# A change to a kernel

A Trainium2 kernel in raw Bass. Each change is traced through the code before it is run; then its result is given, and at the end why.

## The inputs

The reference program's inputs, by name, type and shape:

~~~text
L0_attn_x: float32 [8, 512, 128]
L0_attn_W_qkv: float32 [3072, 128]
L0_attn_b_qkv: float32 [3072]
L0_attn_W_o: float32 [128, 1024]
L0_attn_b_o: float32 [128]
L0_ffn_gate_w: float32 [8, 128]
L0_ffn_w_up: float32 [8, 256, 128]
L0_ffn_w_down: float32 [8, 128, 256]
L0_ffn_expert_bias: float32 [8]
L1_attn_Wq: float32 [128, 128]
L1_attn_Wk: float32 [128, 128]
L1_attn_Wv: float32 [128, 128]
L1_ffn_w_gate: float32 [352, 128]
L1_ffn_w_up: float32 [352, 128]
L1_ffn_w_down: float32 [128, 352]
~~~

## The kernel

This version passes the check below. Parts that the changes do not touch are left out, as marked.

~~~python
from contextlib import ExitStack
import concourse.bass as bass
from concourse import mybir
ALU = mybir.AluOpType
ACT = mybir.ActivationFunctionType
AX = mybir.AxisListType.X
F32 = mybir.dt.float32
F32R = mybir.dt.float32r
BF16 = mybir.dt.bfloat16
I32 = mybir.dt.int32
P = 128
def macaron_kernel(nc, x_in, W_qkv, b_qkv, W_o, b_o, gate_w, w_up, w_down, expert_bias,
                   Wq, Wk, Wv, f_gate, f_up, f_down, out, stages=("moe0", "attn0", "moe1", "ffn0", "attn1", "ffn1")):
    NB, S, D = x_in.shape
    TPB = S // P
    NPAIR = NB // 2
    NE, HID, _ = w_up.shape
    CPE = HID // P
    CH = NE * CPE
    NPR = b_qkv.shape[0] // 3 // P
    DH = P // 2
    HD = NPR * P
    F = f_gate.shape[0]
    FT = -(-F // P)
# ... lines 25 to 31 left out
    with ctx:
        def sb(name, shape, dt=F32):
            return ctx.enter_context(nc.sbuf_tensor(name, shape, dt))
        def psum(name, shape, dt=F32):
# ... lines 36 to 38 left out
        def sems(prefix, names):
            return {n: sem(f"{prefix}_{n}") for n in names.split()}
        bank = [psum(f"bank{i}", [P, 512]) for i in range(8)]
        x = sb("x_res", [P, NB * TPB, D])
        ident = sb("ident", [P, P])
        ident_bf = sb("ident_bf", [P, P], BF16)
        upT_hi = sb("upT_hi", [P, CH, P], F32R)
        upT_lo = sb("upT_lo", [P, CH, P], F32R)
        downT = sb("downT", [P, CH, D])
        gateT_hi = sb("gateT_hi", [P, NE], F32R)
        gateT_lo = sb("gateT_lo", [P, NE], F32R)
        ebias = sb("ebias", [P, NE])
        tri = sb("tri", [P, NE, NE])
        pick = sb("pick", [3 * NE, NE, P], BF16)
# ... lines 53 to 55 left out
        bqk = sb("bqk", [P, NPR, 3])
        bv = sb("bv", [P, HD])
        woT = sb("woT", [P, NPR, D])
        bo = sb("bo", [P, 1])
        fgT = sb("fgT", [P, F])
        fuT = sb("fuT", [P, F])
        fdT = sb("fdT", [P, FT, D])
# ... lines 63 to 72 left out
        stage = carve((2 * CH + 1 + 3 * NPR + NPR) * P).rearrange("p (t d) -> p t d", d=P)
        fstage = carve(3 * FT * P)
        fs_v, fs_e = carve(3 * FT * P), carve(3 * FT * P)
# ... lines 76 to 79 left out
        f_x, f_xv, f_xe = carve(S), carve(S), carve(S)
        f_sg = [carve(F) for _ in range(2)]
        f_h = [carve(F) for _ in range(2)]
        f_v = [carve(F) for _ in range(2)]
        f_e = [carve(F) for _ in range(2)]
        f_q = [carve(FT * P) for _ in range(2)]
        f_xT = [carve(S), sb("f_xT1", [P, S])[:, :]]
        f_qT = [carve(FT * P).rearrange("p (c t) -> p c t", c=FT) for _ in range(2)]
        a_q = [carve(S) for _ in range(2)]
        a_k = [carve(S) for _ in range(2)]
        a_v = [carve(S).rearrange("p (t d) -> p t d", d=D) for _ in range(2)]
        a_p = [carve(S) for _ in range(2)]
        a_pT = [carve(S).rearrange("p (t d) -> p t d", d=D) for _ in range(2)]
        a_y = [carve(S) for _ in range(2)]
        NBK = 3 * FT * P // BLK
        bmax = [sb(f"bmax{i}", [P, NBK]) for i in range(2)]
        bscale = [sb(f"bscale{i}", [P, NBK]) for i in range(2)]
        bnudged = [sb(f"bnudged{i}", [P, NBK]) for i in range(2)]
        binv = [sb(f"binv{i}", [P, NBK]) for i in range(2)]
        xmax = sb("xmax", [P, S // BLK])
        xscale = sb("xscale", [P, S // BLK])
        xnudged = sb("xnudged", [P, S // BLK])
        xinv = sb("xinv", [P, S // BLK])
# ... lines 103 to 106 left out
        q_hi = [sb(f"q_hi{i}", [P, S], F32R) for i in range(2)]
        q_lo = [sb(f"q_lo{i}", [P, S], F32R) for i in range(2)]
        k_hi = [sb(f"k_hi{i}", [P, S], F32R) for i in range(2)]
        k_lo = [sb(f"k_lo{i}", [P, S], F32R) for i in range(2)]
# ... lines 111 to 114 left out
        zT = [sb(f"zT{i}", [P, S]) for i in range(2)]
# ... lines 116 to 120 left out
        yT_hi = [sb(f"yT_hi{i}", [P, S], F32R) for i in range(2)]
        yT_lo = [sb(f"yT_lo{i}", [P, S], F32R) for i in range(2)]
        exp_l = sb("exp_l", [P, TPB, NE])
        den = sb("den", [P, TPB, NE])
        score = sb("score", [P, TPB, NE])
        biased = sb("biased", [P, TPB, NE])
        beats = sb("beats", [P, TPB, NE, NE])
        ties = sb("ties", [P, TPB, NE, NE])
        rank = sb("rank", [P, TPB, NE])
        wsel = sb("wsel", [P, TPB, NE])
        wrest = sb("wrest", [P, TPB, NE])
        w3 = sb("w3", [P, TPB, 3, NE], BF16)
        w3T = [sb(f"w3T{i}", [3 * NE, S], BF16) for i in range(2)]
        wb = [sb(f"wb{i}", [P, S]) for i in range(2)]
        tbuf = [sb(f"tbuf{i}", [P, S]) for i in range(3)]
# ... lines 136 to 143 stand in the diff
            "moe": "stat dch pch rstd yn yT hi lo logit expl pden srec pool redu rank w3 w3Tp w3T u t h d bc wb acc oT outT",
            "attn0": "dch stat pch rstd yn yT hi lo vp misc pq pk hiq hik loq lok s max exp inv vs z zc o oT outT",
            "ffn": "dch stat pch rstd yn yT xq xT g sg u hc0 hc1 hq hT hTc o acc pad",
            "attn1": "dch stat pch rstd yn yT yc pq qc pk kc pv vc s m max exp inv pt ptc o acc",
        }
        M = {}
        own = {}
        for name in stages:
            kind = name if name in kinds else name[:-1]
            if kind not in own:
                own[kind] = [sems(kind, kinds[kind]), 0]
# ... lines 155 to 179 stand in the diff
            blocks = y.shape[1] // BLK
            yb, vb, eb, qb = (t.rearrange("p (b k) -> p b k", k=BLK) for t in (y, val, exp, q))
            wide = [P, blocks, BLK]
            over = lambda t: t[:, 0:blocks].rearrange("p (b a) -> p b a", a=1).broadcast_to(wide)
            MAGIC = 1.5 * 2.0 ** 22
            return [
                lambda: vec.tensor_reduce(mx[:, 0:blocks], yb, AX, ALU.max, apply_absolute_value=True),
                lambda: vec.tensor_scalar(sc[:, 0:blocks], mx[:, 0:blocks], 1.0 / 6.0, 1e-12, ALU.mult, ALU.max),
                lambda: vec.tensor_scalar(nud[:, 0:blocks], sc[:, 0:blocks], 1.0 + 2.0 ** -21, None, ALU.mult),
                lambda: vec.reciprocal(inv[:, 0:blocks], nud[:, 0:blocks]),
                lambda: pool.tensor_tensor(vb, yb, over(inv), ALU.mult),
                lambda: vec.tensor_scalar(exp.bitcast(I32), val.bitcast(I32), 0x7F800000, None, ALU.bitwise_and),
                lambda: vec.tensor_scalar(exp, exp, 1.0, None, ALU.max),
                lambda: vec.scalar_tensor_tensor(val, exp, MAGIC, val, ALU.mult, ALU.add),
                lambda: vec.scalar_tensor_tensor(val, exp, -MAGIC, val, ALU.mult, ALU.add),
                lambda: pool.tensor_tensor(qb, vb, over(sc), ALU.mult),
            ]
# ... lines 197 to 218 stand in the diff
            for w, src in enumerate((Wq, Wk, Wv)):
                sp.dma_start(wqk1[:, w, :], src).then_inc(load["w1"], 16)
        def setup_gpsimd(pool):
            pool.memset(ident[:, :], 0.0).then_inc(setup["id_zero"], 1)
            pool.memset(tri[:, :, :], 1.0).then_inc(setup["id_zero"], 1)
            pool.memset(pick[:, :, :], 0.0).then_inc(setup["id_zero"], 1)
            pool.memset(mask_kq[:, :], 0.0).then_inc(setup["id_zero"], 1)
            pool.memset(mask_qk[:, :], 0.0).then_inc(setup["id_zero"], 1)
            pool.memset(minus_half[:, :], -0.5).then_inc(setup["consts"], 1)
            pool.wait_ge(setup["id_zero"], 5)
            pool.affine_select(out=ident[:, :], in_=ident[:, :], compare_op=ALU.not_equal, fill=1.0,
                               base=0, pattern=[[-1, P]], channel_multiplier=1).then_inc(setup["id"], 1)
            pool.affine_select(out=tri[:, :, :], in_=tri[:, :, :], compare_op=ALU.is_gt, fill=0.0,
                               base=0, pattern=[[1, NE], [-1, NE]], channel_multiplier=0).then_inc(setup["tri"], 1)
            pool.affine_select(out=mask_kq[:, :], in_=mask_kq[:, :], compare_op=ALU.is_ge, fill=NEG,
                               base=0, pattern=[[1, P]], channel_multiplier=-1).then_inc(setup["mask"], 1)
            pool.affine_select(out=mask_qk[:, :], in_=mask_qk[:, :], compare_op=ALU.is_ge, fill=NEG,
                               base=0, pattern=[[-1, P]], channel_multiplier=1).then_inc(setup["mask"], 1)
            for k in range(3):
                if k:
                    pool.wait_ge(setup["pick"], k)
                pool.affine_select(out=pick[:, :, :], in_=pick[:, :, :], compare_op=ALU.not_equal, fill=1.0,
# ... lines 241 to 310 stand in the diff
            for t in range(TPB):
                dve.wait_ge(s["dch"], T.of(links, n, t + 1))
                if t == 0:
                    dve.wait_ge(s["rstd"], T.of(1, n))
# ... lines 315 to 317 left out
        def ln_norm(dve, s, T, n):
            dve.wait_ge(s["rstd"], T.of(1, n + 1))
            dve.wait_ge(s["yT"], T.of(1, n))
            for t in range(TPB):
                nc.vector.tensor_scalar(yn[:, t, :], x[:, T.tile(n, t), :], mv[:, t, 0:1], rstd[:, t:t + 1],
                                        ALU.subtract, ALU.mult).then_inc(s["yn"], 1)
        def ln_rstd(pool, s, T, n, rms=False):
            links = 6 if rms else 1
            k = 0
            def link(ins):
                nonlocal k
                k += 1
                ins.then_inc(s["pch"], 1)
# ... lines 331 to 345 left out
        G = 2 * CH
# ... lines 347 to 359 left out
        def moe_vector(dve, name):
            s, base = M[name]
            LINKS = 8
            def prep_lo(T, n):
                dve.wait_ge(s["hi"], T.at(2, n + 1))
                nc.vector.tensor_tensor(yT_lo[n % 2][:, :], bank[7][:, :], yT_hi[n % 2][:, :].bitcast(F32),
                                        ALU.subtract).then_inc(s["lo"], 1)
            def prep_sigmoid(T, n):
# ... lines 368 to 370 left out
            def prep_rank(T, n):
                dve.wait_ge(s["pool"], T.at(2, n + 1))
                base = n * LINKS + TPB
                bi = biased[:, :, :].rearrange("p t (a e) -> p t a e", a=1).broadcast_to([P, TPB, NE, NE])
                bj = biased[:, :, :].rearrange("p t (e a) -> p t e a", a=1).broadcast_to([P, TPB, NE, NE])
                tr = tri[:, :, :].rearrange("p (a j) i -> p a j i", a=1).broadcast_to([P, TPB, NE, NE])
# ... lines 377 to 379 left out
                nc.vector.tensor_tensor(ties[:, :, :, :], ties[:, :, :, :], tr, ALU.mult).then_inc(s["dch"], 1)
# ... lines 381 to 385 left out
            def chunk(T, g):
                dve.wait_ge(s["u"], T.at(G, g + 1))
                dve.wait_ge(s["wb"], T.at(2 * NE, g // CPE + 1))
                dve.wait_ge(s["h"], T.at(G, max(0, g - 2)))
# ... lines 390 to 397 left out
            def body(T, last):
                for g in range(G):
                    for n, o in ((1, 0), (2, CH)):
# ... lines 401 to 406 left out
                        if g == o + 6:
                            prep_lo(T, n)
                        if g == o + 9:
                            prep_sigmoid(T, n)
# ... lines 411 to 424 stand in the diff
        def moe_gpsimd(pool, name):
            s, base = M[name]
            STEPS = 6
            def prep(T, n):
                k = 0
                def link(ins):
                    nonlocal k
                    k += 1
                    ins.then_inc(s["w3"], 1)
# ... lines 434 to 441 left out
                eb = ebias[:, :].rearrange("p (a e) -> p a e", a=1).broadcast_to([P, TPB, NE])
# ... lines 443 to 450 left out
                link(nc.gpsimd.tensor_tensor(wrest[:, :, :], wsel[:, :, :], w3[:, :, 0, :], ALU.subtract))
                alone(pool)
                link(nc.gpsimd.tensor_copy(w3[:, :, 1, :], wrest[:, :, :]))
                link(nc.gpsimd.tensor_tensor(wsel[:, :, :], wrest[:, :, :], w3[:, :, 1, :], ALU.subtract))
                alone(pool)
                nc.gpsimd.tensor_copy(w3[:, :, 2, :], wsel[:, :, :]).then_inc(s["rank"], 1)
                assert k == STEPS
            def body(T, last):
# ... lines 459 to 465 stand in the diff
            s, base = M[name]
            def prep_hi(T, n):
                act.wait_ge(s["yT"], T.at(2, n + 1))
                act.wait_ge(s["u"], T.at(G, max(0, (n - 1) * CH)))
                nc.scalar.activation(yT_hi[n % 2][:, :], bank[7][:, :], ACT.Copy).then_inc(s["hi"], 1)
            def prep_exp(T, n):
                act.wait_ge(s["logit"], T.at(2, n + 1))
                act.wait_ge(s["pden"], T.at(2, n))
                nc.scalar.activation(exp_l[:, :, :], bank[7][:, 0:TPB * NE], ACT.Exp, scale=-1.0).then_inc(s["expl"], 1)
            def prep_w3T(T, n):
                act.wait_ge(s["w3Tp"], T.at(2, n + 1))
                act.wait_ge(s["bc"], T.at(2 * NE, max(0, (n - 1) * NE)))
                nc.scalar.activation(w3T[n % 2][:, :], bank[7][0:3 * NE, 0:S // 2].bitcast(BF16), ACT.Copy).then_inc(s["w3T"], 1)
            def bcast(T, e):
                act.wait_ge(s["bc"], T.at(2 * NE, e + 1))
                act.wait_ge(s["t"], T.at(G, max(0, CPE * (e - 1))))
                nc.scalar.activation(wb[e % 2][:, :], bank[5][:, :], ACT.Copy).then_inc(s["wb"], 1)
            def square(T, g):
                act.wait_ge(s["t"], T.at(G, g + 1))
                act.wait_ge(s["d"], T.at(G, max(0, g - 2)))
                nc.scalar.activation(hbuf[g % 3][:, :], tbuf[g % 3][:, :], ACT.Square).then_inc(s["h"], 1)
            def evac(T, n):
                act.wait_ge(s["d"], T.at(G, (n + 1) * CH))
                act.wait_ge(s["outT"], T.at(2, n))
                nc.scalar.activation(oT[:, :], bank[3 + n][:, :], ACT.Copy, scale=0.5).then_inc(s["oT"], 1)
            def body(T, last):
                bcast(T, 0)
                for g in range(G):
                    for n, o in ((1, 0), (2, CH)):
                        if n == 2 and last:
                            continue
                        if g == o + 5:
                            prep_hi(T, n)
                        if g == o + 8:
                            prep_exp(T, n)
                        if g == o + 13:
                            prep_w3T(T, n)
                    if g % CPE == CPE - 1 and g + 1 < G:
                        bcast(T, (g + 1) // CPE)
# ... lines 505 to 513 stand in the diff
            s, base = M[name]
            def prep_transpose(T, n):
                pe.wait_ge(s["yn"], T.at(2 * TPB, (n + 1) * TPB))
                pe.wait_ge(s["w3T"], T.at(2, n))
                for t in range(TPB):
                    last = nc.tensor.transpose(bank[7][:, t * P:(t + 1) * P], yn[:, t, :], ident[:, :])
                last.then_inc(s["yT"], 1)
            def prep_logits(T, n):
                pe.wait_ge(s["lo"], T.at(2, n + 1))
                for t in range(TPB):
                    o = bank[7][:, t * NE:(t + 1) * NE]
                    ts = slice(t * P, (t + 1) * P)
                    nc.tensor.matmul(o, yT_hi[n % 2][:, ts], gateT_hi[:, :], start=True, stop=False)
                    nc.tensor.matmul(o, yT_hi[n % 2][:, ts], gateT_lo[:, :], start=False, stop=False)
                    last = nc.tensor.matmul(o, yT_lo[n % 2][:, ts], gateT_hi[:, :], start=False, stop=True)
                last.then_inc(s["logit"], 1)
            def prep_w3(T, n):
                pe.wait_ge(s["rank"], T.at(2, n + 1))
                pe.wait_ge(s["expl"], T.at(2, n + 1))
                dst = bank[7][0:3 * NE, 0:S // 2].bitcast(BF16)
                for t in range(TPB):
                    last = nc.tensor.transpose(dst[:, t * P:(t + 1) * P], w3[:, t, :, :].rearrange("p a e -> p (a e)"),
                                               ident_bf[:, :])
                last.then_inc(s["w3Tp"], 1)
            def bcast(T, e):
                if e % NE == 0:
                    pe.wait_ge(s["w3T"], T.at(2, e // NE + 1))
                pe.wait_ge(s["wb"], T.at(2 * NE, e))
                nc.tensor.matmul(bank[5][:, :], pick[:, e % NE, :], w3T[e // NE % 2][:, :], start=True, stop=True)\
                    .then_inc(s["bc"], 1)
            def up(T, g):
                n, c = g // CH, g % CH
                if c == 0:
                    pe.wait_ge(s["lo"], T.at(2, n + 1))
                pe.wait_ge(s["t"], T.at(G, max(0, g - 2)))
                o = bank[g % 3][:, :]
                nc.tensor.matmul(o, upT_hi[:, c, :], yT_hi[n][:, :], start=True, stop=False)
                nc.tensor.matmul(o, upT_hi[:, c, :], yT_lo[n][:, :], start=False, stop=False)
                nc.tensor.matmul(o, upT_lo[:, c, :], yT_hi[n][:, :], start=False, stop=True).then_inc(s["u"], 1)
            def down(T, g):
                n, c = g // CH, g % CH
                pe.wait_ge(s["h"], T.at(G, g + 1))
                if c == 0:
                    pe.wait_ge(s["oT"], T.at(2, 0))
                nc.tensor.matmul(bank[3 + n][:, :], downT[:, c, :], hbuf[g % 3][:, :], start=c == 0, stop=c == CH - 1)\
                    .then_inc(s["d"], 1)
            def out_transpose(T, n):
                pe.wait_ge(s["oT"], T.at(2, n + 1))
                pe.wait_ge(s["acc"], T.at(2, n))
                for t in range(TPB):
                    last = nc.tensor.transpose(bank[6][:, t * P:(t + 1) * P], oT[:, t * P:(t + 1) * P], ident[:, :])
                last.then_inc(s["outT"], 1)
            def body(T, last):
                bcast(T, 0)
                for g in range(G):
                    for n, o in ((1, 0), (2, CH)):
                        if n == 2 and last:
                            continue
                        if g == o + 4:
                            prep_transpose(T, n)
                        if g == o + 7:
                            prep_logits(T, n)
                        if g == o + 12:
                            prep_w3(T, n)
                    up(T, g)
                    if g % CPE == CPE - 1 and g + 1 < G:
                        bcast(T, (g + 1) // CPE)
                    if g >= 2:
# ... lines 582 to 593 stand in the diff
            body(Turn(0, batches, base), True, False)
            with eng.Fori(1, n - 1) as i:
                body(Turn(i, batches, base), False, False)
            body(Turn(n - 1, batches, base), False, True)
        def active(jj, count, first, last):
            return (jj >= 0 or not first) and jj < count
        def before(k, first):
            return max(0, k) if first else k
        G0 = 2 * NPR
# ... lines 603 to 606 left out
        def attn0_tensor(pe):
            s = M["attn0"]
            def transposes(T, n, use):
                pe.wait_ge(s["yn"], T.of(TPB, n + 1))
                pe.wait_ge(s["misc"], use)
                for t in range(TPB):
                    last = nc.tensor.transpose(bank[7][:, t * P:(t + 1) * P], yn[:, t, :], ident[:, :])
                last.then_inc(s["yT"], 1)
            def v_group(T, n, j, use):
                t, half = j % TPB, j // TPB
                if j == 0:
                    pe.wait_ge(s["lo"], T.of(1, n + 1))
                pe.wait_ge(s["misc"], use)
                ts, hs = slice(t * P, (t + 1) * P), slice(half * S, (half + 1) * S)
# ... lines 621 to 624 left out
            def project(T, g, c):
                n, p = g // NPR, g % NPR
                if p == 0 and c == 0:
                    pe.wait_ge(s["lo"], T.of(1, n + 1))
                pe.wait_ge(s["lok" if c else "loq"], T.at(G0, g))
                ws = slice(p * P, (p + 1) * P)
# ... lines 631 to 635 left out
            def scores(T, g, m, first):
# ... lines 637 to 642 left out
                rows, ks, qs = slice(h * DH, (h + 1) * DH), slice(kt * P, (kt + 1) * P), slice(kt * P, S)
                o = bank[c % 3][:, 0:S - kt * P]
                kh, kl, qh, ql = (t[g % 2][rows, u] for t, u in ((k_hi, ks), (k_lo, ks), (q_hi, qs), (q_lo, qs)))
# ... lines 646 to 649 left out
            def attend(T, g, kt):
# ... lines 651 to 654 left out
                for h in range(2):
                    last = nc.tensor.matmul(bank[5][h * DH:(h + 1) * DH, kt * P:S], vscaled[g % 2][:, 2 * kt + h, :],
# ... lines 657 to 659 left out
            def output(T, g):
                p = g % NPR
                pe.wait_ge(s["zc"], T.at(G0, g + 1))
                if p == 0:
                    pe.wait_ge(s["oT"], T.at(2, g // NPR))
                nc.tensor.matmul(bank[6][:, :], woT[:, p, :], zT[g % 2][:, :], start=p == 0, stop=p == NPR - 1)\
                    .then_inc(s["o"], 1)
            def out_transpose(T, n, use, split):
                pe.wait_ge(s["oT"], T.at(2, n + 1))
                pe.wait_ge(s["misc"], use)
                pe.wait_ge(s["lo"], T.at(2, split))
                for t in range(TPB):
                    last = nc.tensor.transpose(bank[7][:, t * P:(t + 1) * P], oT[:, t * P:(t + 1) * P], ident[:, :])
                last.then_inc(s["outT"], 1)
            def body(T, first, last_turn):
# ... lines 675 to 679 left out
                for g in range(G0):
                    for m in range(T0):
# ... lines 682 to 686 left out
                        if m == 1 and g == NPR + 1 and not last_turn:
                            transposes(T, 2, misc(0))
                        if m == 1 and g == NPR + 2:
# ... lines 690 to 698 left out
                        if m in (3, 6) and NPR + 3 <= g < NPR + 3 + VG // 2 and not last_turn:
                            v_group(T, 2, 2 * (g - NPR - 3) + m // 6, misc())
                        if m >= T0 - TPB and (g >= 1 or not first):
                            attend(T, g - 1, m - (T0 - TPB))
                if last_turn:
                    output(T, G0 - 2)
                    for kt in range(TPB):
                        attend(T, G0 - 1, kt)
                    output(T, G0 - 1)
# ... lines 708 to 713 stand in the diff
            project(Turn(0), 0, 0)
            project(Turn(0), 0, 1)
            steps(pe, 2, body)
        def attn0_vector(dve):
            s = M["attn0"]
            def split_y(T, n):
                dve.wait_ge(s["hi"], T.of(1, n + 1))
                nc.vector.tensor_tensor(yT_lo[n % 2][:, :], bank[7][:, :], yT_hi[n % 2][:, :].bitcast(F32), ALU.subtract)\
                    .then_inc(s["lo"], 1)
            def v_bias(T, n, j):
                t, half = j % TPB, j // TPB
                dve.wait_ge(s["vp"], T.of(VG, n, j + 1))
                if j == 0:
                    dve.wait_ge(s["vs"], T.at(G0, max(0, (n - 1) * NPR)))
                nc.vector.tensor_tensor(v[n % 2][:, t, half * S:(half + 1) * S], bank[7][:, :],
                                        bv[:, half * S:(half + 1) * S], ALU.add).then_inc(s["misc"], 1)
            def split(T, g, c):
                dve.wait_ge(s["hik" if c else "hiq"], T.at(G0, g + 1))
                hi, lo = (k_hi, k_lo) if c else (q_hi, q_lo)
                nc.vector.scalar_tensor_tensor(lo[g % 2][:, :], bank[3 + c][:, :], bqk[:, g % NPR, c:c + 1],
                                               hi[g % 2][:, :].bitcast(F32), ALU.add, ALU.subtract)\
                    .then_inc(s["lok" if c else "loq"], 1)
            def tile_max(T, g, m):
                c = T0 * g + m
                dve.wait_ge(s["s"], T.at(T0 * G0, c + 1))
                nc.vector.tensor_reduce(nmax[g % 2][:, m:m + 1], bank[c % 3][:, 0:S - m // 2 * P], AX, ALU.max, negate=True)\
# ... lines 740 to 748 left out
            def body(T, first, last_turn):
                for g in range(G0):
                    for m in range(T0):
                        tile_max(T, g, m)
                        if m == 1:
# ... lines 754 to 757 left out
                            if g == NPR and not last_turn:
# ... lines 759 to 761 left out
                        if m == 5 and g == NPR and not last_turn:
# ... lines 763 to 765 left out
                        if m == 3 and g == NPR + 1 and not last_turn:
                            split_y(T, 2)
                        if m == 3 and g == NPR + 2:
# ... lines 769 to 771 left out
                        if m == 3 and (g + 1 < G0 or not last_turn):
                            split(T, g + 1, 0)
                        if m == 5 and (g + 1 < G0 or not last_turn):
                            split(T, g + 1, 1)
                        if m in (4, 7) and 3 <= g < 3 + VG // 2:
                            v_bias(T, 1, 2 * (g - 3) + m // 7)
                        if m in (4, 7) and NPR + 3 <= g < NPR + 3 + VG // 2 and not last_turn:
                            v_bias(T, 2, 2 * (g - NPR - 3) + m // 7)
                if last_turn:
                    inverse(T, G0 - 1)
                    add_out(T, 1)
# ... lines 783 to 788 stand in the diff
            split(Turn(0), 0, 0)
            split(Turn(0), 0, 1)
            steps(dve, 2, body)
            dve.wait_ge(s["misc"], NB * (1 + VG))
            nc.vector.engine_nop().then_inc(done["attn0"], 1)
        def attn0_scalar(act):
            s = M["attn0"]
            def round_y(T, n):
                act.wait_ge(s["yT"], T.of(1, n + 1))
                act.wait_ge(s["pk"], T.at(G0, max(0, (n - 1) * NPR)))
                nc.scalar.activation(yT_hi[n % 2][:, :], bank[7][:, :], ACT.Copy).then_inc(s["hi"], 1)
            def rounded(T, g, c):
                act.wait_ge(s["pk" if c else "pq"], T.at(G0, g + 1))
                hi = k_hi if c else q_hi
                nc.scalar.activation(hi[g % 2][:, :], bank[3 + c][:, :], ACT.Identity, bias=bqk[:, g % NPR, c:c + 1])\
                    .then_inc(s["hik" if c else "hiq"], 1)
            def exponent(T, g, m, first):
# ... lines 806 to 809 left out
                nc.scalar.activation(prob[g % 2][:, h, ROWS[kt]:ROWS[kt + 1]], bank[c % 3][:, 0:S - kt * P], ACT.Exp,
                                     bias=nmax[g % 2][:, m:m + 1], accum_out=sums[g % 2][:, m:m + 1]).then_inc(s["exp"], 1)
            def copy_z(T, g, first):
                act.wait_ge(s["z"], T.at(G0, g + 1))
                act.wait_ge(s["o"], T.at(G0, before(g - 1, first)))
                nc.scalar.activation(zT[g % 2][:, :], bank[5][:, :], ACT.Copy).then_inc(s["zc"], 1)
            def evac(T, n):
                act.wait_ge(s["o"], T.at(G0, (n + 1) * NPR))
                act.wait_ge(s["outT"], T.at(2, n))
                nc.scalar.activation(oT[:, :], bank[6][:, :], ACT.Identity, bias=bo[:, :]).then_inc(s["oT"], 1)
            def body(T, first, last_turn):
                for g in range(G0):
                    for m in range(T0):
# ... lines 823 to 827 left out
                        if m == 2 and g == NPR + 1 and not last_turn:
# ... lines 829 to 833 left out
                        if m == 5 and g == NPR + 1:
# ... lines 835 to 841 left out
            act.wait_ge(after("attn0"), 1)
# ... lines 843 to 845 left out
            steps(act, 2, body)
        def attn0_gpsimd(pool):
            s = M["attn0"]
            def scale_v(T, g, first):
                pool.wait_ge(s["inv"], T.at(G0, g + 1))
                if g % NPR == 0:
                    pool.wait_ge(s["misc"], T.at(MISC, 2 * VG if g else VG if first else VG - 1))
                vp = v[g // NPR][:, :, g % NPR * P:(g % NPR + 1) * P].rearrange("p t (h d) -> p t h d", d=DH)
                ri = rinv[g % 2][:, :].rearrange("p (t h a) -> p t h a", h=2, a=1).broadcast_to([P, TPB, 2, DH])
# ... lines 855 to 865 left out
            pool.wait_ge(after("attn0"), 1)
# ... lines 867 to 883 left out
        def ffn_vector(dve, name):
            s, base = M[name]
            def x_step(T, n, k):
                if k:
                    dve.wait_ge(s["xq"], T.of(QSTEPS, n, k))
# ... lines 889 to 926 left out
            dve.wait_ge(after(name), 1)
            for b in range(2):
                nc.vector.memset(f_q[b][:, F:FT * P], 0.0).then_inc(s["pad"], 1)
# ... lines 930 to 936 left out
            nc.vector.engine_nop().then_inc(done[name], 1)
        def ffn_gpsimd(pool, name):
            s, base = M[name]
            def x_part(T, n, k):
                pool.wait_ge(s["xq"], T.of(QSTEPS, n, k))
# ... lines 942 to 961 left out
            pool.wait_ge(after(name), 1)
# ... lines 963 to 967 left out
        def ffn_scalar(act, name):
            s, base = M[name]
            def copy_x(T, n):
                act.wait_ge(s["yT"], T.of(1, n + 1))
                act.wait_ge(s["u"], T.at(JF, max(0, (n - 1) * TPB)))
                nc.scalar.activation(f_xT[n % 2], bank[7][:, :], ACT.Copy).then_inc(s["xT"], 1)
            def silu(T, j, first):
# ... lines 975 to 977 left out
                nc.scalar.activation(f_sg[j % 2], bank[j % 2][:, 0:F], ACT.Silu).then_inc(s["sg"], 1)
# ... lines 979 to 994 left out
            act.wait_ge(after(name), 1)
            copy_x(Turn(0, 2, base), 0)
            steps(act, 2, body, base)
        def ffn_tensor(pe, name):
            s, base = M[name]
            def transpose_x(T, n):
                pe.wait_ge(s["xq"], T.of(QSTEPS, n + 1))
# ... lines 1002 to 1005 left out
            def gate_up(T, j, first):
# ... lines 1007 to 1009 left out
                xt = f_xT[j // TPB][:, j % TPB * P:(j % TPB + 1) * P]
                if j >= 2 or not first:
                    pe.wait_ge(s["sg"], T.at(JF, j - 1))
                nc.tensor.matmul(bank[b][:, 0:F], xt, fgT[:, :], start=True, stop=True).then_inc(s["g"], 1)
                if j >= 2 or not first:
                    pe.wait_ge(s[f"hc{b}"], chain_at(T, j - 2, 1))
                nc.tensor.matmul(bank[2 + b][:, 0:F], xt, fuT[:, :], start=True, stop=True).then_inc(s["u"], 1)
# ... lines 1017 to 1022 left out
            def down(T, j, first):
# ... lines 1024 to 1042 left out
            pe.wait_ge(after(name), 1)
            pe.wait_ge(s["pad"], 2 * (base // NPAIR + 1))
# ... lines 1045 to 1047 left out
        def attn1_tensor(pe):
# ... lines 1049 to 1113 left out
            pe.wait_ge(after("attn1"), 1)
# ... lines 1115 to 1119 left out
        def attn1_vector(dve):
# ... lines 1121 to 1158 left out
            dve.wait_ge(after("attn1"), 1)
# ... lines 1160 to 1163 left out
            steps(dve, 2, body)
            dve.wait_ge(s["acc"], NB * TPB)
            nc.vector.engine_nop().then_inc(done["attn1"], 1)
        def attn1_scalar(act):
            s = M["attn1"]
            def copy_y(T, n):
                act.wait_ge(s["yT"], T.of(1, n + 1))
                nc.scalar.activation(a_y[n % 2], bank[7][:, :], ACT.Copy).then_inc(s["yc"], 1)
            def copy_q(T, n):
                act.wait_ge(s["pq"], T.of(1, n + 1))
                nc.scalar.activation(a_q[n % 2], bank[5][:, :], ACT.Copy).then_inc(s["qc"], 1)
            def exponent(T, j, first):
# ... lines 1176 to 1181 left out
                nc.scalar.activation(a_p[b][:, 0:w], bank[b][:, 0:w], ACT.Exp, scale=SCALE, bias=a_max[b][:, 1:2],
                                     accum_out=a_sum[b][:, :]).then_inc(s["exp"], 1)
            def copy_p(T, j, first):
# ... lines 1185 to 1188 left out
                nc.scalar.activation(a_pT[j % 2][:, 0:w, :], bank[2 + j % 2][:, 0:w * P].rearrange("p (t d) -> p t d", d=P),
                                     ACT.Copy).then_inc(s["ptc"], 1)
# ... lines 1191 to 1202 left out
            act.wait_ge(after("attn1"), 1)
            copy_y(Turn(0), 0)
            copy_q(Turn(0), 0)
            steps(act, 2, body)
        def attn1_gpsimd(pool):
# ... lines 1208 to 1211 left out
                    ln_rstd(pool, s, T, 2)
            pool.wait_ge(after("attn1"), 1)
            ln_rstd(pool, s, Turn(0), 0)
            steps(pool, 2, body)
        block = ctx.enter_context(nc.Block())
# ... lines 1217 to 1223 stand in the diff
        @block.gpsimd
        def _(pool):
            setup_gpsimd(pool)
            for name in stages:
                if name.startswith("moe"):
                    moe_gpsimd(pool, name)
                if name == "attn0":
                    attn0_gpsimd(pool)
                if name.startswith("ffn"):
                    ffn_gpsimd(pool, name)
                if name == "attn1":
# ... lines 1235 to 1241 stand in the diff
                if name == "attn0":
                    attn0_scalar(act)
                if name.startswith("ffn"):
                    ffn_scalar(act, name)
                if name == "attn1":
# ... lines 1247 to 1253 stand in the diff
                if name == "attn0":
                    attn0_vector(dve)
                if name.startswith("ffn"):
                    ffn_vector(dve, name)
                if name == "attn1":
# ... lines 1259 to 1265 stand in the diff
                if name == "attn0":
                    attn0_tensor(pe)
                if name.startswith("ffn"):
                    ffn_tensor(pe, name)
                if name == "attn1":
# ... lines 1271 to 1275 left out
def kernel(**inputs):
# ... lines 1277 to 1282 left out
    for name in _INS:
        a = _np.ascontiguousarray(inputs[name])
        arrays[f"in_{name}_dram"] = a
        args.append(nc.dram_tensor(f"in_{name}_dram", a.shape, _mybir.dt.from_np(a.dtype), kind="ExternalInput").ap())
    for i, (shape, dtype) in enumerate(_OUTS):
        dt = _mybir.dt.from_np(_np.dtype(dtype))
        args.append(nc.dram_tensor(f"out_{i}_dram", shape, dt, kind="ExternalOutput").ap())
# ... lines 1290 to 1293 left out
~~~

## The check

Each version is built for the chip and then run in the instruction-level simulator with its race detector on. The run must end, and the outputs must be finite and agree with the reference within bounds. A version can fail by a data race, a semaphore race, a deadlock, NaN or inf, wrong values, a read of memory that it has not written, or a refusal by the build. The simulator fills memory that was never written with NaN and refuses most reads of bytes that still belong to an earlier tile.

## Change 1, to the kernel above

~~~diff
--- before.py
+++ after.py
@@ -136,8 +136,8 @@
         hbuf = [sb(f"hbuf{i}", [P, S]) for i in range(3)]
         oT = sb("oT", [P, S])
         load = sems("load", "x up down gate bias qkv wo f w1")
-        setup = sems("setup", "id_zero id consts tri pick mask tr hi done pad fq bv bvc")
-        done = sems("done", " ".join(["setup"] + list(stages)))
+        setup = sems("setup", "id_zero id consts tri pick mask tr hi lo pad fq bv bvc")
+        done = sems("done", " ".join(stages))
         stored = sem("stored")
         passed = sem("passed")
         kinds = {
@@ -155,25 +155,31 @@
             M[name] = own[kind][0] if name in kinds else tuple(own[kind])
             own[kind][1] += NPAIR
         def after(name):
-            i = stages.index(name)
-            return done[stages[i - 1]] if i else done["setup"]
+            return done[stages[stages.index(name) - 1]]
         def alone(eng):
             eng.sem_inc(passed, 1)
-        def setup_groups():
-            for g in range(CH // 4):
-                yield [stage[:, 4 * g + k, :] for k in range(4)], upT_hi[:, 4 * g:4 * g + 4, :], upT_lo[:, 4 * g:4 * g + 4, :], load["up"]
-            for g in range(CH // 4):
-                yield [stage[:, CH + 4 * g + k, :] for k in range(4)], downT[:, 4 * g:4 * g + 4, :], None, load["down"]
-            yield [stage[0:NE, 2 * CH, :]], gateT_hi[:, :], gateT_lo[:, :], load["gate"]
+        def weight_groups():
             flat_hi, flat_lo = (w[:, :, :].rearrange("p c n -> p (c n)") for w in (qkvT_hi, qkvT_lo))
-            for g in range(3 * NPR // 4):
-                cols = slice(g * S, (g + 1) * S)
-                yield [stage[:, Q0 + 4 * g + k, :] for k in range(4)], flat_hi[:, cols], flat_lo[:, cols], load["qkv"]
-            for g in range(NPR // 4):
-                yield [stage[:, O0 + 4 * g + k, :] for k in range(4)], woT[:, 4 * g:4 * g + 4, :], None, load["wo"]
-            for w, dst in enumerate((fgT[:, :], fuT[:, :])):
-                yield [fstage[0:min(P, F - t * P), (w * FT + t) * P:(w * FT + t + 1) * P] for t in range(FT)], dst, None, None
-            yield [fstage[:, (2 * FT + t) * P:(2 * FT + t + 1) * P] for t in range(FT)], fdT[:, :, :], None, None
+            router = [([stage[0:NE, 2 * CH, :]], gateT_hi[:, :], gateT_lo[:, :], load["gate"], 16)]
+            up = [([stage[:, 4 * g + k, :] for k in range(4)], upT_hi[:, 4 * g:4 * g + 4, :], upT_lo[:, 4 * g:4 * g + 4, :],
+                   load["up"], 16) for g in range(CH // 4)]
+            down = [([stage[:, CH + 4 * g + k, :] for k in range(4)], downT[:, 4 * g:4 * g + 4, :], None, load["down"], 16)
+                    for g in range(CH // 4)]
+            qkv = [([stage[:, Q0 + 4 * g + k, :] for k in range(4)], flat_hi[:, g * S:(g + 1) * S], flat_lo[:, g * S:(g + 1) * S],
+                    load["qkv"], 48) for g in range(3 * NPR // 4)]
+            wo = [([stage[:, O0 + 4 * g + k, :] for k in range(4)], woT[:, 4 * g:4 * g + 4, :], None, load["wo"], 16)
+                  for g in range(NPR // 4)]
+            fp4 = [([fstage[0:min(P, F - t * P), (w * FT + t) * P:(w * FT + t + 1) * P] for t in range(FT)], dst, None,
+                    setup["fq"], QSTEPS) for w, dst in enumerate((fgT[:, :], fuT[:, :]))]
+            fp4 += [([fstage[:, (2 * FT + t) * P:(2 * FT + t + 1) * P] for t in range(FT)], fdT[:, :, :], None,
+                     setup["fq"], QSTEPS)]
+            return router + up, down, qkv + wo, fp4
+        QSTEPS = 10
+        PARTS = [len(part) for part in ([0] * (1 + CH // 4), [0] * (CH // 4), [0] * NPR, [0] * 3)]
+        def numbered(part):
+            n0 = sum(PARTS[:part])
+            return [(n0 + i, bank[7] if part == 3 else bank[(n0 + i) % 4], group)
+                    for i, group in enumerate(weight_groups()[part])]
         Q0 = 2 * CH + 1
         O0 = Q0 + 3 * NPR
         def quant_steps(vec, pool, y, val, exp, q, mx, sc, nud, inv):
@@ -197,22 +203,22 @@
         def setup_sync(sp):
             xt = x_in.rearrange("b (t p) d -> p (b t) d", p=P)
             sp.dma_start(x[:, 0:TPB, :], xt[:, 0:TPB, :]).then_inc(load["x"], 16)
+            sp.dma_start(stage[0:NE, 2 * CH, :], gate_w).then_inc(load["gate"], 16)
             sp.dma_start(stage[:, 0:CH, :], w_up.rearrange("e (c p) d -> p (e c) d", p=P)).then_inc(load["up"], 16)
+            sp.dma_start(ebias[:, :], expert_bias.rearrange("(a e) -> a e", a=1).broadcast_to([P, NE])).then_inc(load["bias"], 16)
             sp.dma_start(stage[:, CH:2 * CH, :].rearrange("p (e c) h -> p e (c h)", c=CPE),
                          w_down.rearrange("e p h -> p e h")).then_inc(load["down"], 16)
-            sp.dma_start(stage[0:NE, 2 * CH, :], gate_w).then_inc(load["gate"], 16)
-            sp.dma_start(ebias[:, :], expert_bias.rearrange("(a e) -> a e", a=1).broadcast_to([P, NE])).then_inc(load["bias"], 16)
             wq = W_qkv.rearrange("(p r c) m -> c r p m", r=P, c=3)
             for c in range(3):
                 sp.dma_start(stage[:, Q0 + c * NPR:Q0 + (c + 1) * NPR, :], wq[c]).then_inc(load["qkv"], 16)
             sp.dma_start(stage[:, O0:O0 + NPR, :].rearrange("p t d -> p (t d)"), W_o).then_inc(load["wo"], 16)
+            sp.dma_start(x[:, TPB:, :], xt[:, TPB:, :]).then_inc(load["x"], 16)
             for w, src in enumerate((f_gate, f_up)):
                 for t in range(FT):
                     rows = min(P, F - t * P)
                     sp.dma_start(fstage[0:rows, (w * FT + t) * P:(w * FT + t + 1) * P], src[t * P:t * P + rows, :])\
                       .then_inc(load["f"], 16)
             sp.dma_start(fstage[:, 2 * FT * P:2 * FT * P + F], f_down).then_inc(load["f"], 16)
-            sp.dma_start(x[:, TPB:, :], xt[:, TPB:, :]).then_inc(load["x"], 16)
             with nc.allow_non_contiguous_dma("a few hundred biases"):
                 sp.dma_start(bqk[:, :, :], b_qkv.rearrange("(p r c) -> r p c", r=P, c=3)).then_inc(load["w1"], 16)
                 sp.dma_start(bo[:, :], b_o.rearrange("(d a) -> d a", a=1)).then_inc(load["w1"], 16)
@@ -241,70 +247,44 @@
                                    base=-k * NE, pattern=[[-1, NE], [0, P]], channel_multiplier=1).then_inc(setup["pick"], 1)
             pool.wait_ge(setup["id"], 1)
             pool.tensor_copy(ident_bf[:, :], ident[:, :]).then_inc(setup["id"], 1)
-        def setup_tensor(pe):
-            pe.wait_ge(setup["id"], 2)
-            for n, (tiles, hi, lo, loaded) in enumerate(setup_groups()):
-                if loaded is None:
-                    pe.wait_ge(setup["fq"], QSTEPS)
-                else:
-                    pe.wait_ge(loaded, 48 if loaded is load["qkv"] else 16)
-                if n >= 4:
-                    pe.wait_ge(setup["hi"], n - 3)
-                    pe.wait_ge(setup["done"], n - 3)
+        def weights_tensor(pe, part):
+            for n, b, (tiles, hi, lo, ready, count) in numbered(part):
+                pe.wait_ge(ready, count)
+                back = 1 if part == 3 else 4
+                if n >= back:
+                    pe.wait_ge(setup["hi"], n - back + 1)
+                    pe.wait_ge(setup["lo"], n - back + 1)
                 for k, tile in enumerate(tiles):
                     rows = tile.shape[0]
-                    last = nc.tensor.transpose(bank[n % 4][:, k * P:k * P + rows], tile, ident[0:rows, 0:rows])
+                    last = nc.tensor.transpose(b[:, k * P:k * P + rows], tile, ident[0:rows, 0:rows])
                 last.then_inc(setup["tr"], 1)
-            pe.wait_ge(load["w1"], 16 * 5)
-            for p in range(NPR):
-                last = nc.tensor.matmul(bank[4 + p // 4][:, p % 4 * P:(p % 4 + 1) * P], bqk[:, p, 2:3].broadcast_to([P, P]),
-                                        ident[:, :], start=p % 4 == 0, stop=p % 4 == 3, skip_group_check=True)
-            last.then_inc(setup["bv"], 1)
-        QSTEPS = 10
-        def setup_scalar(act):
-            for n, (tiles, hi, lo, loaded) in enumerate(setup_groups()):
+        def weights_scalar(act, part):
+            for n, b, (tiles, hi, lo, ready, count) in numbered(part):
                 act.wait_ge(setup["tr"], n + 1)
                 width = sum(t.shape[0] for t in tiles)
-                src = bank[n % 4][:, 0:width]
+                nc.scalar.activation(hi, b[:, 0:width], ACT.Copy).then_inc(setup["hi"], 1)
+        def weights_vector(dve, part):
+            for n, b, (tiles, hi, lo, ready, count) in numbered(part):
+                dve.wait_ge(setup["hi"], n + 1)
+                width = sum(t.shape[0] for t in tiles)
                 if lo is not None:
-                    nc.scalar.activation(hi, src, ACT.Copy).then_inc(setup["hi"], 1)
+                    ins = nc.vector.tensor_tensor(lo, b[:, 0:width], hi.bitcast(F32), ALU.subtract)
                 else:
-                    nc.scalar.activation(hi, src, ACT.Copy).then_inc(setup["hi"], 1)
-        def setup_vector(dve):
+                    ins = nc.vector.engine_nop()
+                ins.then_inc(setup["lo"], 1)
+        def pad_vector(dve):
             rest = F - (FT - 1) * P
             nc.vector.memset(fstage[rest:P, (FT - 1) * P:FT * P], 0.0).then_inc(setup["pad"], 1)
             nc.vector.memset(fstage[rest:P, (2 * FT - 1) * P:2 * FT * P], 0.0).then_inc(setup["pad"], 1)
             nc.vector.memset(fstage[:, 2 * FT * P + F:3 * FT * P], 0.0).then_inc(setup["pad"], 1)
-            dve.wait_ge(load["bias"], 16)
-            groups = list(setup_groups())
-            split = [n for n, g in enumerate(groups) if g[2] is not None]
-            for n, (tiles, hi, lo, loaded) in enumerate(groups):
-                if n == split[-1] + 1:
-                    dve.wait_ge(load["f"], 16 * (2 * FT + 1))
-                    dve.wait_ge(setup["pad"], 3)
-                    steps = quant_steps(nc.vector, nc.vector, fstage, fs_v, fs_e, fstage, bmax[0], bscale[0], bnudged[0], binv[0])
-                    assert len(steps) == QSTEPS
-                    for k, step in enumerate(steps):
-                        step().then_inc(setup["fq"], 1)
-                        dve.wait_ge(setup["fq"], k + 1)
-                dve.wait_ge(setup["hi"], n + 1)
-                width = sum(t.shape[0] for t in tiles)
-                if lo is not None:
-                    ins = nc.vector.tensor_tensor(lo, bank[n % 4][:, 0:width], hi.bitcast(F32), ALU.subtract)
-                else:
-                    ins = nc.vector.engine_nop()
-                ins.then_inc(setup["done"], 1)
-            dve.wait_ge(setup["bv"], 1)
-            for h in range(NPR // 4):
-                nc.vector.tensor_copy(bv[:, h * S:(h + 1) * S], bank[4 + h][:, :]).then_inc(setup["bvc"], 1)
-            dve.wait_ge(setup["bvc"], NPR // 4)
-            dve.wait_ge(setup["done"], n + 1)
-            dve.wait_ge(load["x"], 32)
-            dve.wait_ge(setup["tri"], 1)
-            dve.wait_ge(setup["mask"], 2)
-            dve.wait_ge(setup["pick"], 3)
-            dve.wait_ge(setup["consts"], 1)
-            nc.vector.engine_nop().then_inc(done["setup"], 1)
+        def quantise_vector(dve, k):
+            if k == 0:
+                dve.wait_ge(load["f"], 16 * (2 * FT + 1))
+                dve.wait_ge(setup["pad"], 3)
+            else:
+                dve.wait_ge(setup["fq"], k)
+            quant_steps(nc.vector, nc.vector, fstage, fs_v, fs_e, fstage, bmax[0], bscale[0], bnudged[0], binv[0])[k]()\
+                .then_inc(setup["fq"], 1)
         def ln_stats(dve, s, T, n, links):
             for t in range(TPB):
                 nc.vector.bn_stats(st6[:, t, :], x[:, T.tile(n, t), :]).then_inc(s["dch"], 1)
@@ -411,14 +391,27 @@
                         if g == o + 11:
                             prep_rank(T, n)
                     chunk(T, g)
+                    if name == stages[0] and last and 3 <= g < 3 + 2 * QSTEPS and g % 2:
+                        quantise_vector(dve, (g - 3) // 2)
                     if g == CH + 4:
                         add_out(T, 0)
+                if name == stages[0] and last:
+                    weights_vector(dve, 3)
                 add_out(T, 1)
-            dve.wait_ge(after(name), 1)
+            if name == stages[0]:
+                dve.wait_ge(load["x"], 16)
+            else:
+                dve.wait_ge(after(name), 1)
             ln_stats(dve, s, Turn(0, 2, base), 0, LINKS)
             ln_norm(dve, s, Turn(0, 2, base), 0)
-            for step in (prep_lo, prep_sigmoid, prep_rank):
+            for part, step in enumerate((prep_lo, prep_sigmoid, prep_rank)):
+                if name == stages[0]:
+                    weights_vector(dve, part)
+                    if part == 2:
+                        dve.wait_ge(setup["tri"], 1)
                 step(Turn(0, 2, base), 0)
+            if name == stages[0]:
+                dve.wait_ge(load["x"], 32)
             turns(dve, body, base)
             dve.wait_ge(s["acc"], Turn(NPAIR, 2, base).of(1, 0))
             nc.vector.engine_nop().then_inc(done[name], 1)
@@ -459,7 +452,11 @@
                 prep(T, 1)
                 if not last:
                     prep(T, 2)
-            pool.wait_ge(after(name), 1)
+            if name == stages[0]:
+                pool.wait_ge(setup["consts"], 1)
+                pool.wait_ge(load["bias"], 16)
+            else:
+                pool.wait_ge(after(name), 1)
             prep(Turn(0, 2, base), 0)
             turns(pool, body, base)
         def moe_scalar(act, name):
@@ -505,9 +502,14 @@
                     square(T, g)
                     if g == CH + 2:
                         evac(T, 0)
+                    if name == stages[0] and last and g == G - 4:
+                        weights_scalar(act, 3)
                 evac(T, 1)
-            act.wait_ge(after(name), 1)
-            for step in (prep_hi, prep_exp, prep_w3T):
+            if name != stages[0]:
+                act.wait_ge(after(name), 1)
+            for part, step in enumerate((prep_hi, prep_exp, prep_w3T)):
+                if name == stages[0]:
+                    weights_scalar(act, part)
                 step(Turn(0, 2, base), 0)
             turns(act, body, base)
         def moe_tensor(pe, name):
@@ -582,12 +584,22 @@
                         down(T, g - 2)
                     if g == CH + 3:
                         out_transpose(T, 0)
+                    if name == stages[0] and last and g == G - 4:
+                        weights_tensor(pe, 3)
                 down(T, G - 2)
                 down(T, G - 1)
                 out_transpose(T, 1)
-            pe.wait_ge(after(name), 1)
-            for step in (prep_transpose, prep_logits, prep_w3):
+            if name == stages[0]:
+                pe.wait_ge(setup["id"], 2)
+            else:
+                pe.wait_ge(after(name), 1)
+            for part, step in enumerate((prep_transpose, prep_logits, prep_w3)):
+                if name == stages[0]:
+                    weights_tensor(pe, part)
                 step(Turn(0, 2, base), 0)
+            if name == stages[0]:
+                pe.wait_ge(setup["lo"], sum(PARTS[:3]))
+                pe.wait_ge(setup["pick"], 3)
             turns(pe, body, base)
         def steps(eng, batches, body, base=0):
             n = NB // batches
@@ -708,6 +720,13 @@
                     out_transpose(T, 1, misc(), 2)
                 assert use == MISC + 1 - VG if last_turn else use == MISC
             pe.wait_ge(after("attn0"), 1)
+            pe.wait_ge(load["w1"], 16 * 5)
+            for p in range(NPR):
+                last = nc.tensor.matmul(bank[p // 4][:, p % 4 * P:(p % 4 + 1) * P], bqk[:, p, 2:3].broadcast_to([P, P]),
+                                        ident[:, :], start=p % 4 == 0, stop=p % 4 == 3, skip_group_check=True)
+            last.then_inc(setup["bv"], 1)
+            pe.wait_ge(setup["mask"], 2)
+            pe.wait_ge(setup["bvc"], NPR // 4)
             transposes(Turn(0), 0, 0)
             for j in range(VG):
                 v_group(Turn(0), 0, j, j)
@@ -783,6 +802,10 @@
             dve.wait_ge(after("attn0"), 1)
             ln_stats(dve, s, Turn(0), 0, A_LINKS)
             ln_norm(dve, s, Turn(0), 0)
+            dve.wait_ge(setup["bv"], 1)
+            for h in range(NPR // 4):
+                nc.vector.tensor_copy(bv[:, h * S:(h + 1) * S], bank[h][:, :]).then_inc(setup["bvc"], 1)
+            dve.wait_ge(setup["bvc"], NPR // 4)
             split_y(Turn(0), 0)
             for j in range(VG):
                 v_bias(Turn(0), 0, j)
@@ -1217,7 +1240,7 @@
         @block.sync
         def _(sp):
             setup_sync(sp)
-            sp.wait_ge(done[stages[-1]] if stages else done["setup"], 1)
+            sp.wait_ge(done[stages[-1]], 1)
             ot = out.rearrange("b (t p) d -> p (b t) d", p=P)
             sp.dma_start(ot, x[:, :, :]).then_inc(stored, 16)
             sp.wait_ge(stored, 16)
@@ -1235,7 +1258,6 @@
                     attn1_gpsimd(pool)
         @block.scalar
         def _(act):
-            setup_scalar(act)
             for name in stages:
                 if name.startswith("moe"):
                     moe_scalar(act, name)
@@ -1247,7 +1269,7 @@
                     attn1_scalar(act)
         @block.vector
         def _(dve):
-            setup_vector(dve)
+            pad_vector(dve)
             for name in stages:
                 if name.startswith("moe"):
                     moe_vector(dve, name)
@@ -1259,7 +1281,6 @@
                     attn1_vector(dve)
         @block.tensor
         def _(pe):
-            setup_tensor(pe)
             for name in stages:
                 if name.startswith("moe"):
                     moe_tensor(pe, name)
~~~

### Trace

1. The diff in order.
 - `setup` gains `lo` and loses `done`; `done["setup"]` goes away.
 - `after` loses its first-stage case. `weight_groups` gives four parts and `numbered` gives each group a number and bank: `bank[n % 4]`, or `bank[7]` for part 3.
 - `setup_sync` moves the `gate`, `bias` and second `x` DMAs.
 - `weights_tensor`, `weights_scalar`, `weights_vector`, `pad_vector` and `quantise_vector` replace the setup routines; semaphores `tr`, `hi`, `lo`, `fq`, `pad`.
 - The vector, scalar and tensor MoE bodies gain these calls for `stages[0]`; vector, gpsimd and tensor gain waits on `load["x"]`, `tri`, `consts`, `bias`, `id`, `lo` and `pick`.
 - The `bv` matmuls and copies move into attn0, on banks 0 and up. The scalar, vector and tensor block functions lose their setup calls.

2. Numbering. `PARTS` has 1+CH/4, CH/4, NPR and 3 entries. Part 2 holds 3·NPR/4 + NPR/4 groups, which is NPR when NPR is a multiple of 4. Let n0 be the sum of the first three. Part 3 is numbers n0, n0+1, n0+2. The numbers run without a gap, so `tr`, `hi` and `lo` count correctly.

3. Prologue banks. Are the four banks reused safely in parts 0 to 2? For n=4 the tensor queue waits `hi` ≥ 1 and `lo` ≥ 1. `lo` 1 follows the vector read of bank 0, or a no-op behind `hi`. The prologue's own steps use bank 7, not banks 0 to 3. Before the body, `pe.wait_ge(setup["lo"], sum(PARTS[:3]))` covers bank 0 before `up(0)`. This closes.

4. Prologue order across engines. Tensor does part 0, transpose, part 1, logits, part 2, w3. Scalar does part 0, hi, part 1, exp, part 2, w3T. Vector does part 0, lo, part 1, sigmoid, part 2, rank, after `ln_norm`. Part 0 on tensor may wait for `lo`, which vector raises after `ln_norm`; that needs `x` and `rstd` from pool, not tensor's later work. Pool needs `consts` and `bias`, both produced independently. No cycle is visible here.

5. Removed waits. `tri` moves before `prep_rank`, `consts` before pool's prep, `pick` before the tensor body, and `mask` to tensor in attn0 before `transposes`. Mask readers in attn0 follow tensor's work. The `bv` matmuls write banks 0 upward after `after("attn0")`, and `bvc` holds tensor until the copies finish. Nothing is lost here on the printed lines.

6. Loading of `x`. Vector waits `load["x"]` ≥ 16, while two DMAs, each adding 16, share that semaphore with nothing between them. Can the second DMA's early +1s fill the count? The Trainium skill's DMA page says that with two DMAs in flight on one semaphore, a lower wait can pass before the first has landed, and that completion is not FIFO per issuing engine. `ln_stats` would then read tiles 0 to TPB-1 early. The old code waited only for 32. This is a real hazard on some schedules; whether it bites depends on the second DMA, issued behind several large ones, finishing on some engines early. It stays open as a possible semaphore race.

7. Quantisation in the last turn. Vector calls `quantise_vector` for odd g from 3 to 21, k = 0 to 9. Step k waits `fq` ≥ k, raised by step k-1 on the same queue; step 0 waits `f` and `pad`. G = 2·CH must exceed 21; the printed `g == o + 13` with o = CH needs CH ≥ 14, so G ≥ 28. Taking CH = 16, G = 32. All ten steps are issued well before g = 28 finishes on vector. So `fq` reaches 10, and that part closes.

8. Bank 7 in the last turn. Is the last prep's reader done before part 3 overwrites it? Tensor's `bcast` at e = NE waits `w3T` for n=1, and it runs at g = CH-1, before G-4. Prep n=2 is skipped under `last`. This closes.

9. Part 3 across engines. Tensor, at g = 28, has issued `up(28)` and `down(26)`, then calls `weights_tensor(pe, 3)` with `back = 1`.
 - Number n0: waits `hi` ≥ n0 and `lo` ≥ n0, both met by parts 0 to 2. It transposes, then `tr` becomes n0+1.
 - Scalar, at its own g = 28, after `square(28)`, waits `tr` ≥ n0+1, copies, and `hi` becomes n0+1. `square(28)` needs `t` 29, which needs `u` 29, raised by `up(28)`.
 - Number n0+1: tensor waits `hi` ≥ n0+1, met, and `lo` ≥ n0+1.
 Who raises `lo` to n0+1? Only `weights_vector`; the `None` case does so with `engine_nop`. In vector's body, `weights_vector(dve, 3)` stands after the `for g` loop.

10. Can vector get out of that loop? `chunk(T, 29)` waits `u` ≥ T.at(G, 30), raised by `up(29)`. Tensor issues `up(29)` only at g = 29, after part 3 completes. So tensor waits for `lo` n0+1, vector waits for `u` 30, and neither can move. Scalar also stops, at `tr` ≥ n0+2. For another CH the same holds, with g = G-4 and `up(G-3)` in place of these numbers. No printed line raises `lo` elsewhere.

11. Weighing. The cycle is met on every schedule, at the second part-3 group of the first stage's last turn. The shared `load["x"]` semaphore is met earlier but only possibly, depending on how DMA completions interleave. The forecast is that the run stops in a deadlock, with a semaphore race on `load["x"]` as the alternative.

Verdict before the run: it deadlocks (chance of passing: 3 in 100).

### Result

The version failed with a semaphore race.

~~~text
SemaphoreRace: SP (I-61) increments semaphore 100:load_x from 16 to 32 and is not ordered after DVE (I-4455)'s wait for it >= 16, which can be met by SP (I-52) (incremented it to 16) and also by this update: on hardware the wait may pass after either.
~~~

## Trying a fix

Step 6 found it: SP I-61, the second `x` DMA, takes `load_x` from 16 to 32, unordered after DVE I-4455's wait for 16, while I-52 alone must satisfy it. The second DMA needs its own semaphore. Step 10's cycle also stands, so `weights_vector(dve, 3)` moves to `G - 4`.

~~~diff
--- before.py
+++ after.py
@@ -136,5 +136,5 @@
         hbuf = [sb(f"hbuf{i}", [P, S]) for i in range(3)]
         oT = sb("oT", [P, S])
-        load = sems("load", "x up down gate bias qkv wo f w1")
+        load = sems("load", "x xrest up down gate bias qkv wo f w1")
         setup = sems("setup", "id_zero id consts tri pick mask tr hi lo pad fq bv bvc")
         done = sems("done", " ".join(stages))
@@ -213,5 +213,5 @@
                 sp.dma_start(stage[:, Q0 + c * NPR:Q0 + (c + 1) * NPR, :], wq[c]).then_inc(load["qkv"], 16)
             sp.dma_start(stage[:, O0:O0 + NPR, :].rearrange("p t d -> p (t d)"), W_o).then_inc(load["wo"], 16)
-            sp.dma_start(x[:, TPB:, :], xt[:, TPB:, :]).then_inc(load["x"], 16)
+            sp.dma_start(x[:, TPB:, :], xt[:, TPB:, :]).then_inc(load["xrest"], 16)
             for w, src in enumerate((f_gate, f_up)):
                 for t in range(FT):
@@ -396,6 +396,6 @@
                     if g == CH + 4:
                         add_out(T, 0)
-                if name == stages[0] and last:
-                    weights_vector(dve, 3)
+                    if name == stages[0] and last and g == G - 4:
+                        weights_vector(dve, 3)
                 add_out(T, 1)
             if name == stages[0]:
@@ -412,5 +412,5 @@
                 step(Turn(0, 2, base), 0)
             if name == stages[0]:
-                dve.wait_ge(load["x"], 32)
+                dve.wait_ge(load["xrest"], 16)
             turns(dve, body, base)
             dve.wait_ge(s["acc"], Turn(NPAIR, 2, base).of(1, 0))
~~~

Each `x` semaphore now has one DMA, so 16 can only mean that this DMA landed. At `G - 4` vector has finished `chunk`, which needs only `up(G - 4)`, already issued, and then raises `lo` once per group between scalar's copies, so tensor can go on. One semaphore is added where the change removed one. Left-out uses of `load["x"]` or of the staging space remain the risk, judged small. Chance of passing: 82 in 100.

The patched version passed the check.

The run confirms the patched version under the check; it was not run on a chip. The split of `load["x"]` cures the reported race and gives up no early start; waiting for 32 first would. No run tested the move of `weights_vector(dve, 3)` alone, and its `hi` waits now stand before `chunk(T, G - 3)`. "needs only `up(G - 4)`" is false: `chunk` also waits for `wb` and `h`.

## Why change 1 failed

A `wait_ge` for a sum of whole increments is sound when any increment it did not count is ordered after the wait or after the increments it counted; the message objects because the second load is ordered after neither. Before the change the one printed wait, `dve.wait_ge(load["x"], 32)`, was for the total of both loads, so it tested no partial count.

A run on a chip could go wrong: the Trainium skill's DMA page says a later DMA's engine completions can fill the count before the earlier data has landed, and reports stale partitions observed on trn2. `ln_stats` could then read `x` tiles not yet written.

The trace in hindsight. Step 6 found the fault but left it as "a real hazard on some schedules", and step 11 ranked it below the deadlock because it was "only possibly" met. The assumption was that the check needs an unlucky interleaving. The message objects to the missing order itself, which the printed code shows: no wait on SP separates the two DMAs. The wait also stands in the vector prologue, long before the last turn, so it is met first.

Steps 9 and 10 recount correctly, but the message reports only the semaphore race, so no run shown here confirms the deadlock. The patched version does not have that cycle: vector raises `lo` for part 3 inside its loop, after `chunk(T, G - 4)`, so tensor can reach `up(G - 3)`.

To carry over. When a wait is for less than a semaphore's total, and an increment that it does not count is ordered neither after the wait nor after the increments that it counts, treat it as a semaphore race that the check reports without an unlucky schedule, and rank it by where the wait stands in the program.
